# A change to a kernel

A Trainium2 kernel in raw Bass. Each change is traced through the code before it is run; then its result is given, and at the end why.

## The reference

~~~python
import numpy as np
import jax
import jax.numpy as jnp
def _softmax(x, axis=-1):
    return jax.nn.softmax(x, axis=axis)
def _gelu(x):
    return jax.nn.gelu(x, approximate=True)
def _silu(x):
    return jax.nn.silu(x)
def _sigmoid(x):
    return jax.nn.sigmoid(x)
def _layernorm(x, axis=-1, eps=1e-05):
    m = jnp.mean(x, axis=axis, keepdims=True)
    v = jnp.var(x, axis=axis, keepdims=True)
    return (x - m) / jnp.sqrt(v + eps)
def _scatter_add(tgt, idx, src, axis=0):
    return tgt.at[idx].add(src)
def _segment_sum(src, seg, n):
    return jax.ops.segment_sum(src, seg, n)
kernel_name = 'mk_seq_preln_d1_jaxref_r8_1cd66c'
def setup_inputs(seed: int=0):
    np.random.seed(seed)
    _w = jnp.asarray
    def _L0_attn_setup():
        import jax, jax.numpy as jnp
        import numpy as np
        B, S, D, H, L, F = (4, 256, 128, 16, 8, 512)
        DH = D // H
        def _ln(x, g, b):
            m = jnp.mean(x, axis=-1, keepdims=True)
            v = jnp.mean((x - m) ** 2, axis=-1, keepdims=True)
            return (x - m) * jax.lax.rsqrt(v + 1e-05) * g + b
        def _phi(t):
            return jax.nn.elu(t) + 1.0
        key = jax.random.key(seed)
        ks = jax.random.split(key, 12)
        s = 0.02
        n = jax.random.normal
        return {'x': n(ks[0], (B, S, D), jnp.float32), 'Wq': n(ks[1], (L, D, D), jnp.float32) * s, 'bq': jnp.zeros((L, D), jnp.float32), 'Wk': n(ks[2], (L, D, D), jnp.float32) * s, 'bk': jnp.zeros((L, D), jnp.float32), 'Wv': n(ks[3], (L, D, D), jnp.float32) * s, 'bv': jnp.zeros((L, D), jnp.float32), 'Wo': n(ks[4], (L, D, D), jnp.float32) * s, 'bo': jnp.zeros((L, D), jnp.float32), 'g1': jnp.ones((L, D), jnp.float32), 'be1': jnp.zeros((L, D), jnp.float32), 'g2': jnp.ones((L, D), jnp.float32), 'be2': jnp.zeros((L, D), jnp.float32), 'W1': n(ks[5], (L, D, F), jnp.float32) * s, 'c1': jnp.zeros((L, F), jnp.float32), 'W2': n(ks[6], (L, F, D), jnp.float32) * s, 'c2': jnp.zeros((L, D), jnp.float32), 'gf': jnp.ones((D,), jnp.float32), 'bef': jnp.zeros((D,), jnp.float32)}
    _L0_attn_in = _L0_attn_setup()
    def _L0_ffn_setup():
        import jax, jax.numpy as jnp
        import numpy as np
        E = 8
        K = 2
        D = 128
        H = 4 * D
        EPS = 1e-05
        TEMP = 1.5
        key = jax.random.key(seed)
        ks = jax.random.split(key, 6)
        B, T = (2, 256)
        x = jax.random.normal(ks[0], (B, T, D), dtype=jnp.float32)
        gamma = jnp.ones((D,), dtype=jnp.float32)
        beta = jnp.zeros((D,), dtype=jnp.float32)
        router_w = jax.random.normal(ks[1], (E, D), dtype=jnp.float32) * 0.02
        W1 = jax.random.normal(ks[2], (E, D, H), dtype=jnp.float32) * 0.02
        W2 = jax.random.normal(ks[3], (E, H, D), dtype=jnp.float32) * 0.02
        return {'x': x, 'gamma': gamma, 'beta': beta, 'router_w': router_w, 'W1': W1, 'W2': W2}
    _L0_ffn_in = _L0_ffn_setup()
    _d = {'L0_attn_x': _L0_attn_in['x'], 'L0_attn_Wq': _L0_attn_in['Wq'], 'L0_attn_bq': _L0_attn_in['bq'], 'L0_attn_Wk': _L0_attn_in['Wk'], 'L0_attn_bk': _L0_attn_in['bk'], 'L0_attn_Wv': _L0_attn_in['Wv'], 'L0_attn_bv': _L0_attn_in['bv'], 'L0_attn_Wo': _L0_attn_in['Wo'], 'L0_attn_bo': _L0_attn_in['bo'], 'L0_attn_g1': _L0_attn_in['g1'], 'L0_attn_be1': _L0_attn_in['be1'], 'L0_attn_g2': _L0_attn_in['g2'], 'L0_attn_be2': _L0_attn_in['be2'], 'L0_attn_W1': _L0_attn_in['W1'], 'L0_attn_c1': _L0_attn_in['c1'], 'L0_attn_W2': _L0_attn_in['W2'], 'L0_attn_c2': _L0_attn_in['c2'], 'L0_attn_gf': _L0_attn_in['gf'], 'L0_attn_bef': _L0_attn_in['bef'], 'L0_ffn_gamma': _L0_ffn_in['gamma'], 'L0_ffn_beta': _L0_ffn_in['beta'], 'L0_ffn_router_w': _L0_ffn_in['router_w'], 'L0_ffn_W1': _L0_ffn_in['W1'], 'L0_ffn_W2': _L0_ffn_in['W2']}
    _x0 = _d['L0_attn_x']
    _d['L0_attn_x'] = jax.random.normal(jax.random.fold_in(jax.random.key(seed), 1), (16, 256, 128), dtype=_x0.dtype)
    del _x0
    return _d
def reference(L0_attn_x, L0_attn_Wq, L0_attn_bq, L0_attn_Wk, L0_attn_bk, L0_attn_Wv, L0_attn_bv, L0_attn_Wo, L0_attn_bo, L0_attn_g1, L0_attn_be1, L0_attn_g2, L0_attn_be2, L0_attn_W1, L0_attn_c1, L0_attn_W2, L0_attn_c2, L0_attn_gf, L0_attn_bef, L0_ffn_gamma, L0_ffn_beta, L0_ffn_router_w, L0_ffn_W1, L0_ffn_W2):
    def _L0_attn_ref(x, Wq, bq, Wk, bk, Wv, bv, Wo, bo, g1, be1, g2, be2, W1, c1, W2, c2, gf, bef):
        import jax, jax.numpy as jnp
        import numpy as np
        B, S, D, H, L, F = (4, 256, 128, 16, 8, 512)
        DH = D // H
        def _ln(x, g, b):
            m = jnp.mean(x, axis=-1, keepdims=True)
            v = jnp.mean((x - m) ** 2, axis=-1, keepdims=True)
            return (x - m) * jax.lax.rsqrt(v + 1e-05) * g + b
        def _phi(t):
            return jax.nn.elu(t) + 1.0
        b, s, d = x.shape
        def layer(h, p):
            wq, bq_, wk, bk_, wv, bv_, wo, bo_, g1_, be1_, g2_, be2_, w1, c1_, w2, c2_ = p
            q = _phi((h @ wq + bq_).reshape(b, s, H, DH))
            k = _phi((h @ wk + bk_).reshape(b, s, H, DH))
            v = (h @ wv + bv_).reshape(b, s, H, DH)
            kv = jnp.einsum('bshd,bshm->bhdm', k, v)
            z = 1.0 / (jnp.einsum('bshd,bhd->bsh', q, k.sum(axis=1)) + 1e-06)
            att = jnp.einsum('bshd,bhdm,bsh->bshm', q, kv, z).reshape(b, s, d)
            h = h + att @ wo + bo_
            h = _ln(h, g1_, be1_)
            y = jax.nn.gelu(h @ w1 + c1_, approximate=False) @ w2 + c2_
            return (_ln(h + y, g2_, be2_), None)
        params = (Wq, bq, Wk, bk, Wv, bv, Wo, bo, g1, be1, g2, be2, W1, c1, W2, c2)
        h, _ = jax.lax.scan(layer, x, params)
        return _ln(h, gf, bef)
    def _L0_ffn_ref(x, gamma, beta, router_w, W1, W2):
        import jax, jax.numpy as jnp
        import numpy as np
        E = 8
        K = 2
        D = 128
        H = 4 * D
        EPS = 1e-05
        TEMP = 1.5
        res = x
        mu = jnp.mean(x, axis=-1, keepdims=True)
        var = jnp.mean(jnp.square(x - mu), axis=-1, keepdims=True)
        xn = (x - mu) * jax.lax.rsqrt(var + EPS) * gamma + beta
        logits = jnp.einsum('btd,ed->bte', xn, router_w)
        probs = jax.nn.softmax(logits / TEMP, axis=-1)
        w, idx = jax.lax.top_k(probs, K)
        wdense = jnp.sum(jax.nn.one_hot(idx, E, dtype=w.dtype) * w[..., None], axis=-2)
        h = jax.nn.silu(jnp.einsum('btd,edf->betf', xn, W1))
        y = jnp.einsum('betf,efd->betd', h, W2)
        out = jnp.einsum('bte,betd->btd', wdense, y)
        return out + res
    x = L0_attn_x
    x = x + _L0_attn_ref(_layernorm(x, axis=-1), L0_attn_Wq, L0_attn_bq, L0_attn_Wk, L0_attn_bk, L0_attn_Wv, L0_attn_bv, L0_attn_Wo, L0_attn_bo, L0_attn_g1, L0_attn_be1, L0_attn_g2, L0_attn_be2, L0_attn_W1, L0_attn_c1, L0_attn_W2, L0_attn_c2, L0_attn_gf, L0_attn_bef)
    x = x + _L0_ffn_ref(_layernorm(x, axis=-1), L0_ffn_gamma, L0_ffn_beta, L0_ffn_router_w, L0_ffn_W1, L0_ffn_W2)
    return x
_drawn_inputs = setup_inputs
def setup_inputs(seed=0):
    import zlib
    import numpy as np
    out = dict(_drawn_inputs(seed))
    spreads = {'L0_attn_bq': (0.0, 2.0),
     'L0_attn_bk': (0.0, 2.0),
     'L0_attn_bv': (0.0, 0.1),
     'L0_attn_bo': (0.0, 0.1),
     'L0_attn_g1': (1.0, 0.2),
     'L0_attn_be1': (0.0, 0.1),
     'L0_attn_g2': (1.0, 0.2),
     'L0_attn_be2': (0.0, 0.1),
     'L0_attn_c1': (0.0, 0.1),
     'L0_attn_c2': (0.0, 0.1),
     'L0_attn_gf': (1.0, 0.2),
     'L0_attn_bef': (0.0, 0.1),
     'L0_ffn_gamma': (1.0, 0.6),
     'L0_ffn_beta': (0.0, 0.8)}
    factors = {'L0_attn_Wq': 153.253,
     'L0_attn_Wk': 102.48,
     'L0_ffn_router_w': 8.0,
     'L0_ffn_W1': 8.0,
     'L0_ffn_W2': 8.0}
    for name, (base, spread) in spreads.items():
        noise = np.random.default_rng([zlib.crc32(name.encode()), seed]).standard_normal(out[name].shape)
        drawn = base * np.exp(spread * noise) if base else spread * noise
        out[name] = jnp.asarray(drawn.astype(out[name].dtype))
    for name, factor in factors.items():
        out[name] = (out[name] * factor).astype(out[name].dtype)
    return out
~~~

## The kernel

This version passes the check below. Parts that the changes do not touch are left out, as marked.

~~~python
from contextlib import ExitStack
import numpy as np
import concourse.bass as bass
from concourse import mybir
F32 = mybir.dt.float32
F32R = mybir.dt.float32r
ALU = mybir.AluOpType
ACT = mybir.ActivationFunctionType
AX = mybir.AxisListType
P = 128
LAYERS = 8
EXPERTS = 8
HEADS, HEAD = 16, 8
FF = 4
HALVES = 8
T = 4
# ... lines 17 to 22 left out
DEN_EPS = 1e-6
INV_TEMP = 1.0 / 1.5
KVW = P + HEADS
# ... lines 26 to 30 left out
C_GAMMA, C_BETA = 72, 73
# ... lines 32 to 59 left out
ROWS = 8
R_GIN, R_BIN, R_BO = 0, 1, 2
R_G1, R_B1, R_C2 = 3, 4, 5
R_BK = 6
def wait(eng, sem, count):
    if not isinstance(count, int) or count > 0:
        eng.wait_ge(sem, count)
# ... lines 67 to 70 left out
def upto(l, s, h, per=1, base=0):
    return l * (HALVES * per) + per * (2 * s + h + 1 + base)
# ... lines 73 to 87 left out
    return HALVES + 2 * sum(k < LAYERS - 1 for k, _ in ORDER[:i]) + h + 1
def flipped_upto(l, s, h):
    return flips_upto(l * SLOTS + s, h)
def input_upto(l, s, h):
    l, p = ORDER[l * SLOTS + s]
    return flips_upto(ORDER.index((l - 1, p)), h) if l else 2 * p + h + 1
def banks_upto(l, s):
    i = l * SLOTS + s
    while ORDER[i][0] == LAYERS - 1:
        i -= 1
    return flips_upto(i, 1)
def build(nc, x, rows, cols, wqkv, wo, w1, w2, router, out):
    ctx = ExitStack()
    with ctx:
        def sb(name, shape, dt=F32):
# ... lines 103 to 114 stand in the diff
        xt_lo = sb("xt_lo", [P, HALVES, N], F32R)
# ... lines 116 to 121 stand in the diff
        row = sb("row", [P, 2, ROWS, P])
        col = sb("col", [P, C_END])
        bq_neg = sb("bq_neg", [P, LAYERS])
        bq_one = sb("bq_one", [P, LAYERS])
        raw_qkv = sb("raw_qkv", [P, QKV])
        raw_w1 = sb("raw_w1", [P, N])
        scaled_qkv = sb("scaled_qkv", [P, QKV])
        scaled_w1 = sb("scaled_w1", [P, N])
        third_w1 = sb("third_w1", [P, N])
        next_qkv = sb("next_qkv", [P, 2, QKV], F32R)
        this_qkv = sb("this_qkv", [P, 2, QKV], F32R)
        next_w1 = sb("next_w1", [P, 2, N], F32R)
        this_w1 = sb("this_w1", [P, 2, N], F32R)
        this_wo = sb("this_wo", [P, P])
        this_w2 = sb("this_w2", [P, FF, P])
# ... lines 137 to 140 left out
        two = range(2)
        eq = [sb(f"eq{h}", [P, N]) for h in two]
        heads = sb("heads", [P, EXPERTS, N])
        qt = [heads[:, h, :] for h in two]
        kt = [sb(f"kt{h}", [P, T, P]) for h in two]
        ek = [heads[:, 2 + h, :].rearrange("p (t n) -> p t n", t=T) for h in two]
        v = [sb(f"v{h}", [P, T, VW]) for h in two]
        kv = [sb(f"kv{h}", [P, 2, KVW]) for h in two]
        den = [sb(f"den{h}", [P, T, HEADS]) for h in two]
        rec = [sb(f"rec{h}", [P, T, HEADS]) for h in two]
        att = [heads[:, 4 + h, :].rearrange("p (t n) -> p t n", t=T) for h in two]
        att_t = [heads[:, 6 + h, :] for h in two]
        w2_all = heads[:, :, :].rearrange("p e (c n) -> p e c n", c=FF)
        s1 = [sb(f"s1{h}", [P, T, P]) for h in two]
        s2 = [sb(f"s2{h}", [P, T, P]) for h in two]
        x1_hi = [sb(f"x1_hi{h}", [P, N], F32R) for h in two]
        x1_lo = [sb(f"x1_lo{h}", [P, N], F32R) for h in two]
        res_f = [sb(f"res_f{h}", [P, T, P]) for h in two]
        hid = [sb(f"hid{h}", [P, FF, N]) for h in two]
# ... lines 160 to 186 left out
        offset = [sb(f"offset{k}", [P, 2 * T, EXPERTS]) for k in two]
# ... lines 188 to 233 left out
        end_gin, end_bin, end_g1 = row[:, 0:1, R_BO, :], row[:, 0:1, R_C2, :], row[:, 1:2, R_BO, :]
        def x_t(k):
            return eq[k][:, 0:P]
        def y_slot(k):
            if k < 2 * T:
                return kt[k // T][:, k % T, :]
            if k < 4 * T:
                return hid[(k // T) % 2][:, 1, (k % T) * P:(k % T + 1) * P]
            return res_f[(k // T) % 2][:, k % T, :]
        def loaded(u, k):
            return (xt_hi, xt_lo)[k][:, u].bitcast(F32).rearrange("p (t n) -> p t n", t=T)
        x_in = [sem(f"x_in{u}") for u in range(HALVES)]
        col_in, row_in, router_in = sem("col_in"), sem("row_in"), sem("router_in")
        raw_in, last_in = sem("raw_in"), sem("last_in")
        qkv_in, wo_in, w1_in, w2_in = sem("qkv_in"), sem("wo_in"), sem("w1_in"), sem("w2_in")
        out_done = sem("out_done")
        pool_passed, act_passed, dve_passed, sp_passed = (
            sem(n) for n in ("pool_passed", "act_passed", "dve_passed", "sp_passed"))
        const_step, const_done, rows_summed = sem("const_step"), sem("const_done"), sem("rows_summed")
        qkv_scaled, qkv_split = sem("qkv_scaled"), sem("qkv_split")
        w1_scaled, w1_split = sem("w1_scaled"), sem("w1_split")
        gain_done, gain1_done = sem("gain_done"), sem("gain1_done")
# ... lines 256 to 262 stand in the diff
        den_done, rec_done, att_done = sem("den_done"), sem("rec_done"), sem("att_done")
        s1_done, stat1_done, mv1_done, x1_done, x1_lo_done = (sem(n) for n in ("s1_done", "stat1_done", "mv1_done", "x1_done", "x1_lo_done"))
        s2_done, stat2_done, mv2_done, x2_done, xt_lo_done = (sem(n) for n in ("s2_done", "stat2_done", "mv2_done", "x2_done", "xt_lo_done"))
        var1_done, pow1_done, rstd1_done = sem("var1_done"), sem("pow1_done"), sem("rstd1_done")
        var2_done, pow2_done, rstd2_done = sem("var2_done"), sem("pow2_done"), sem("rstd2_done")
        resf_mul, resf_done, resa_mul, resa_done = (sem(n) for n in ("resf_mul", "resf_done", "resa_mul", "resa_done"))
        offset_done, mv0_done, std0_done, outer_done, bef_in = (
            sem(n) for n in ("offset_done", "mv0_done", "std0_done", "outer_done", "bef_in"))
        p_step, mvg_done, std_done, fin_ready = (sem(n) for n in ("p_step", "mvg_done", "std_done", "fin_ready"))
        xn_done, xrow_done, fin_scaled = sem("xn_done"), sem("xrow_done"), sem("fin_scaled")
        ft_mm, xnt_done = sem("ft_mm"), sem("xnt_done")
        r_prep, rb_mm, rb_done, r_mm, r_sub, r_ex, r_step = (
            sem(n) for n in ("r_prep", "rb_mm", "rb_done", "r_mm", "r_sub", "r_ex", "r_step"))
        member_done, count_done, rank_mm, over_done, slot_done, table_done = (
            sem(n) for n in ("member_done", "count_done", "rank_mm", "over_done", "slot_done", "table_done"))
# ... lines 278 to 288 left out
        def times(k, ring, n):
            return (n - k + ring - 1) // ring if n > k else 0
# ... lines 291 to 295 left out
        block = ctx.enter_context(nc.Block())
        @block.sync
        def _(sp):
# ... lines 299 to 324 left out
            def load_rows(l, ring):
                if not isinstance(l, int) or l > 1:
                    wait_apart(sp, resf_done, l * 8 - 8, sp_passed)
                    wait_apart(sp, v_done, l * 8 - 8, sp_passed)
                sp.dma_start(row[:, ring:ring + 1].rearrange("p l r n -> p (l r n)"),
# ... lines 330 to 340 left out
            def layer(l, ring):
                load_raw(l + 1)
                set_w1(l)
                load_rows(l + 1, 1 - ring)
# ... lines 345 to 348 left out
            def load_end_rows():
                for kind, to, summed in ((R_GIN, end_gin, LAST), (R_BIN, end_bin, LAST), (R_G1, end_g1, LAYERS)):
                    wait(sp, rows_summed, summed * 8)
                    sp.dma_start(to, rows[LAYERS:LAYERS + 1, kind * P:(kind + 1) * P].rearrange("l n -> (l n)")
                                 .partition_broadcast(P).unsqueeze(1)).then_inc(last_in, 16)
            def fill(first):
                if isinstance(first, int) and first == 0:
                    sp.wait_ge(const_done, 1)
                sp.dma_start(xs.rearrange("(n p) c -> p n c", p=P)[:, bass.ds(first, FILL)],
                             pad[:, :, :].to_broadcast([P, FILL, XW])).then_inc(filled, 16)
# ... lines 359 to 409 left out
            def load_results(u):
# ... lines 411 to 416 left out
                for k in two:
# ... lines 418 to 425 left out
                if b >= N_BLOCKS - 2 - EARLY and b < N_BLOCKS - 2:
                    load_results(b - N_BLOCKS + 2 + EARLY)
            for u in range(EARLY - 2):
                store(u)
            for u in range(EARLY, HALVES):
                load_results(u)
            for u in range(EARLY - 2, HALVES):
                store(u)
            sp.wait_ge(out_done, 16 * HALVES)
        @block.gpsimd
        def _(pool):
            g = nc.gpsimd
            g.memset(ident[:, :], 0.0).then_inc(const_step, 1)
            g.memset(mask[:, :], 1.0).then_inc(const_step, 1)
# ... lines 440 to 445 stand in the diff
            g.affine_select(out=ident[:, :], in_=ident[:, :], compare_op=ALU.not_equal, fill=1.0, base=0,
                            pattern=[[-1, P]], channel_multiplier=1).then_inc(const_step, 1)
            same = mask[:, 0:P].rearrange("p (a b) -> p a b", b=HEAD)
            g.affine_select(out=same, in_=same, compare_op=ALU.is_ge, fill=0.0, base=0,
                            pattern=[[-HEAD, HEADS], [0, HEAD]], channel_multiplier=1).then_inc(const_step, 1)
            memb = mask[:, P:KVW]
            g.affine_select(out=memb, in_=memb, compare_op=ALU.is_ge, fill=0.0, base=0,
                            pattern=[[-HEAD, HEADS]], channel_multiplier=1).then_inc(const_step, 1)
            pool.wait_ge(const_step, 10)
            g.affine_select(out=same, in_=same, compare_op=ALU.is_ge, fill=0.0, base=HEAD - 1,
                            pattern=[[HEAD, HEADS], [0, HEAD]], channel_multiplier=-1).then_inc(const_step, 1)
            g.affine_select(out=memb, in_=memb, compare_op=ALU.is_ge, fill=0.0, base=HEAD - 1,
                            pattern=[[HEAD, HEADS]], channel_multiplier=-1).then_inc(const_step, 1)
            for e in range(EXPERTS):
# ... lines 460 to 539 left out
            def rows_of(kind, ring):
                return row[:, ring:ring + 1, kind, :].to_broadcast([P, T, P])
            def sum_rows(l, ring):
                wait(pool, row_in, l * 16 + 16)
                for kind, other in ((R_BIN, R_BO), (R_B1, R_C2)):
                    r = row[:, ring, kind, :]
                    g.tensor_tensor(r, r, row[:, ring, other, :], ALU.add).then_inc(rows_summed, 4)
# ... lines 547 to 556 left out
            def scale_resid(l, s, h):
# ... lines 558 to 560 left out
                r = end_gin.to_broadcast([P, T, P]) if final(l, s) else rows_of(R_GIN, (layer_at(l, s) + 1) % 2)
# ... lines 562 to 564 left out
            def offset_resid(l, s, h):
                u = half_at(l, s, h)
                r = end_bin.to_broadcast([P, T, P]) if final(l, s) else rows_of(R_BIN, (layer_at(l, s) + 1) % 2)
# ... lines 568 to 595 left out
            def offset_input(u):
# ... lines 597 to 599 left out
                g.tensor_tensor(x_all[:, u], x_all[:, u], bef[:, :].unsqueeze(1).to_broadcast([P, T, P]),
# ... lines 601 to 616 left out
            def slot(l, ring, s, first, last):
# ... lines 618 to 653 left out
                if s == 1 and not last:
                    sum_rows(l + 1, 1 - ring)
# ... lines 656 to 699 left out
        def _(act):
            a = nc.scalar
            def load_table(func, column, loaded, count):
                wait(act, loaded, count)
                a.activation(warm[:, column:column + 1], ones[:, 0:1], func).then_inc(loaded, 1)
            def phi_q(l, s, h):
                of = layer_at(l, s)
                if begins_layer(l, s) and h == 0:
                    wait(act, bias_done, of * 8 + 8)
                wait(act, q_mm, upto(l, s, h))
                wait_apart(act, qt_done, upto(l, s - 1, h), act_passed)
                a.activation(eq[h][:, :], ps(3 * h), ACT.Relu, bias=bq_neg[:, bass.ds(of, 1)], scale=-1.0).then_inc(q_rel, 1)
                wait(act, q_rel, upto(l, s, h))
                a.activation(eq[h][:, :], eq[h][:, :], ACT.Exp, scale=-1.0).then_inc(q_exp, 1)
# ... lines 714 to 722 stand in the diff
                a.activation(x1_hi[h][:, :], ps(7 if h == 0 else 0), ACT.Copy).then_inc(x1_hi_done, 1)
            def gelu(l, s, h):
                lw = layer_at(l, s)
                if l == 0:
                    wait(act, resa_done, HALVES)
                for c in range(FF):
                    if c == 0:
                        wait(act, w2_mm, upto(l, s - 1, h))
                    wait_apart(act, w1_mm, upto(l, s, h, per=FF) - (FF - 1 - c), act_passed)
                    a.activation(hid[h][:, c, :], ps(3 + h + c), ACT.Gelu,
                                 bias=col[:, bass.ds(lw * FF + (C_C1 + c), 1)]).then_inc(hid_done, 1)
            def copy_att(l, s, h):
                wait(act, attt_mm, upto(l, s, h))
                wait(act, wo_mm, upto(l, s - 1, h))
                a.activation(att_t[h][:, :], ps(2 * h), ACT.Copy).then_inc(attt_sb, 1)
            def split_xt(l, s, h):
                wait(act, t2_mm, flipped_upto(l, s, h))
                wait(act, kvp_mm, upto(l, s, h))
                a.activation(xt_hi[:, half_at(l, s, h)], ps(4 + h), ACT.Copy).then_inc(xt_hi_done, 1)
            def scale_rows(i, src, dst, tile_sem):
                for t in range(T):
                    ins = a.activation(dst[:, t, :], src[:, t, :], ACT.Identity, bias=shift[i][:, t:t + 1],
                                       scale=rstd[i][:, t:t + 1])
                ins.then_inc(tile_sem, 1)
            def feature_rows(u):
                act.wait_ge(ft_mm, u + 1)
                wait(act, r_mm, u // 2)
                a.activation(xn_t[u % 2][:, :], ps(flip_bank(u)), ACT.Copy).then_inc(xnt_done, 1)
# ... lines 751 to 756 left out
            def last_norm2(s, h):
                act.wait_ge(rstd2_done, upto(LAST, s, h, base=8))
                for t in range(T):
                    at = h * T + t
                    ins = a.activation(s2[h][:, t, :], s2[h][:, t, :], ACT.Identity, bias=g_shift[s][:, at:at + 1],
                                       scale=g_std[s][:, at:at + 1])
# ... lines 763 to 766 left out
            def start_split(u):
                wait(act, t2_mm, u + 1)
                a.activation(xt_hi[:, u], ps(START_BANK[u]), ACT.Copy).then_inc(xt_hi_done, 1)
# ... lines 770 to 777 left out
            def slot(l, s, first, last):
# ... lines 779 to 816 left out
                load_table(ACT.Exp, 1, exp_table, l * SLOTS + s)
# ... lines 818 to 822 left out
            def token_tiles(u, tiles):
# ... lines 824 to 827 left out
                for t in tiles:
                    a.activation(xrow[u % XROW][:, 0, t, 0:P], x_all[:, u, t, :], ACT.Identity,
                                 bias=n_shift[p][:, at + t:at + t + 1], scale=n_std[p][:, at + t:at + t + 1]
# ... lines 831 to 837 left out
            def keep_sum(u):
                p, at = u // 2, (u % 2) * T
                act.wait_ge(fin_ready, p + 1)
                for t in range(T):
                    ins = a.activation(x_all[:, u, t, :], x_all[:, u, t, :], ACT.Identity,
                                       bias=g_shift[p][:, at + t:at + t + 1], scale=g_one[p][:, at + t:at + t + 1])
                ins.then_inc(fin_scaled, 1)
            def exponentials(p):
                act.wait_ge(r_sub, p + 1)
                a.activation(ex[:, :, :], rel[:, :, :], ACT.Exp, scale=INV_TEMP).then_inc(r_ex, 1)
            def silu(b):
                act.wait_ge(up_mm, b + 1)
                wait(act, down_mm, b - 1)
                a.activation(hid[b % 2][:, 0, :], ps(4 + b % 2), ACT.Silu).then_inc(up_done, 1)
            def block_features(b):
                act.wait_ge(xf_mm, b + 1)
                wait(act, up_mm, b - 1)
                a.activation(x_t(b % 2), ps(2)[:, 0:P], ACT.Identity, bias=col[:, C_BETA:C_BETA + 1],
                             scale=col[:, C_GAMMA:C_GAMMA + 1]).then_inc(x_t_done, 1)
# ... lines 857 to 909 left out
                    keep_sum((b - 61) // 2)
        @block.vector
        def _(dve):
            d = nc.vector
            stats = [0]
            def moments(i, src, stats, mvs, count):
                for t in range(T):
                    ins = d.bn_stats(stat[i][:, t, :], src[:, t, :])
                ins.then_inc(stats, 1)
                wait_apart(dve, stats, count, dve_passed)
                for t in range(T):
                    ins = d.bn_aggr(mv[i][:, t, :], stat[i][:, t, :])
                ins.then_inc(mvs, 1)
            def keys_values(l, s, h):
# ... lines 924 to 941 stand in the diff
                d.scalar_tensor_tensor(out=qt[h][:, :], in0=ps(3 * h), scalar=bq_one[:, bass.ds(layer_at(l, s), 1)],
# ... lines 943 to 950 stand in the diff
                src = ps(1 + h).rearrange("p (q n) -> p q n", q=2)
                d.tensor_tensor(kv[h][:, :, 0:P], src[:, :, 0:P],
                                mask[:, 0:P].unsqueeze(1).to_broadcast([P, 2, P]), ALU.mult)
                d.tensor_tensor(kv[h][:, :, P:KVW], src[:, :, P:P + 1].to_broadcast([P, 2, HEADS]),
                                mask[:, P:KVW].unsqueeze(1).to_broadcast([P, 2, HEADS]), ALU.mult).then_inc(kv_done, 1)
# ... lines 956 to 973 stand in the diff
                wait(dve, resa_done, resid_upto(l, s, h))
                wait(dve, t1_mm, upto(l, s - 1, h))
                wait(dve, resf_mul, upto(l, s - 1, h))
                d.tensor_tensor(s1[h][:, :, :], ps(7 - h).rearrange("p (t n) -> p t n", t=T), res_a[:, u],
                                ALU.add).then_inc(s1_done, 1)
            def moments1(l, s, h):
                wait(dve, s1_done, upto(l, s, h))
                wait(dve, rstd1_done, upto(l, s - 1, h))
                moments(h, s1[h], stat1_done, mv1_done, upto(l, s, h))
            def lo_x1(l, s, h):
                wait(dve, x1_hi_done, upto(l, s, h))
                wait(dve, w1_mm, upto(l, s - 1, h, per=FF))
                d.tensor_tensor(x1_lo[h][:, :], ps(7 if h == 0 else 0), x1_hi[h][:, :].bitcast(F32),
                                ALU.subtract).then_inc(x1_lo_done, 1)
            def add_res2(l, s, h):
# ... lines 989 to 996 left out
                d.tensor_tensor(s2[h][:, :, :], ps(down_bank(l, s, h)).rearrange("p (t n) -> p t n", t=T),
                                res_f[h][:, :, :], ALU.add).then_inc(s2_done, 1)
            def moments2(l, s, h):
                wait(dve, s2_done, upto(l, s, h))
                wait(dve, rstd2_done, upto(l, s - 1, h, base=8))
                moments(2 + h, s2[h], stat2_done, mv2_done, upto(l, s, h, base=8))
            def low_part(u, b):
                d.tensor_tensor(xt_lo[:, u], ps(b), xt_hi[:, u].bitcast(F32), ALU.subtract).then_inc(xt_lo_done, 1)
            def lo_xt(l, s, h):
                wait(dve, xt_hi_done, flipped_upto(l, s, h))
                low_part(half_at(l, s, h), 4 + h)
            def biases(l, ring):
                wait(dve, bias_mm, l * 8 + 8)
                wait(dve, row_in, l * 16 + 16)
                b = ps(1)
# ... lines 1012 to 1018 stand in the diff
                                       op0=ALU.add, op1=ALU.add)
                d.tensor_tensor(c1, b[:, 260:260 + FF], c1, ALU.add).then_inc(bias_done, 8)
            def start(u):
                dve.wait_ge(x_in[u], 16)
                moments(2 + u, x_all[:, u], stat2_done, mv2_done, u + 1)
            def start_lo(u):
                wait(dve, xt_hi_done, u + 1)
                low_part(u, START_BANK[u])
            start(0)
            start(1)
            dve.wait_ge(qkv_split, 4)
            d.tensor_tensor(this_qkv[:, 1, :], raw_qkv[:, :], this_qkv[:, 0, :].bitcast(F32),
                            ALU.subtract).then_inc(qkv_split, 4)
            start(2)
# ... lines 1033 to 1044 left out
            def half_moments(k, u, src, mvs):
                p, at = u // 2, (u % 2) * T
                for t in range(T):
                    ins = d.bn_stats(f_stat[k][:, at + t, :], src[:, u, t, :])
# ... lines 1049 to 1063 left out
            def last_inv(s):
                dve.wait_ge(mv2_done, upto(LAST, s, 1, base=8))
                for h in two:
# ... lines 1067 to 1105 left out
            def slot(l, ring, s, first, last):
# ... lines 1107 to 1158 left out
                if s == 2 and not last:
                    biases(l + 1, 1 - ring)
                if s == 2 and last:
                    dve.wait_ge(rb_mm, 1)
                    d.tensor_copy(r_bias[:, :, :], ps(1)[:, 0:2 * EXPERTS].rearrange("p (k e) -> p k e", k=2)
# ... lines 1164 to 1182 left out
            def last_residual(u):
                dve.wait_ge(x2_done, upto(LAST, u // 2, u % 2, base=8))
                link(d.tensor_tensor(res_a[:, u], s2[u % 2][:, :, :], end_gin.to_broadcast([P, T, P]), ALU.mult))
                d.tensor_tensor(res_a[:, u], res_a[:, u], end_bin.to_broadcast([P, T, P]), ALU.add).then_inc(z_done, 1)
                dve.wait_ge(z_done, u - T + 1)
            def over_experts(x):
                return x.unsqueeze(2).to_broadcast([P, 2 * T, EXPERTS])
            def logits(p):
# ... lines 1191 to 1194 left out
                link(d.tensor_tensor(offset[k][:, :, :], over_experts(n_shift[p][:, :]),
                                     r_bias[:, 1:2, :].to_broadcast([P, 2 * T, EXPERTS]), ALU.mult))
                link(d.tensor_tensor(offset[k][:, :, :], offset[k][:, :, :],
                                     r_bias[:, 0:1, :].to_broadcast([P, 2 * T, EXPERTS]), ALU.add))
                dve.wait_ge(r_mm, p + 1)
                link(d.tensor_tensor(raw[:, :, :], ps(1)[:, 0:2 * T * EXPERTS].rearrange("p (t e) -> p t e", t=2 * T),
# ... lines 1201 to 1204 left out
            def choose(src, k):
                link(d.scalar_tensor_tensor(out=key[:, :, :], in0=src, scalar=0.0,
                                            in1=order[:, :].unsqueeze(1).to_broadcast([P, 2 * T, EXPERTS]),
# ... lines 1208 to 1230 left out
            def slots(p):
# ... lines 1232 to 1234 left out
                rank = ps(1)[:, 2 * T * EXPERTS:4 * T * EXPERTS].rearrange("p (t e) -> p t e", t=2 * T)
                link(d.tensor_tensor(place[:, :, :], rank,
                                     region[GROUP_OF[p]][:, :].unsqueeze(1).to_broadcast([P, 2 * T, EXPERTS]), ALU.add))
                for k in two:
# ... lines 1239 to 1243 left out
                count = ps(1)[0:1, 4 * T * EXPERTS:4 * T * EXPERTS + EXPERTS]
                d.tensor_tensor(over[:, :, 0:many], count.unsqueeze(2).to_broadcast([1, EXPERTS, many]),
                                least.unsqueeze(1).to_broadcast([1, EXPERTS, many]), ALU.is_gt if ends else ALU.is_ge
# ... lines 1247 to 1260 left out
            def table(p):
# ... lines 1262 to 1268 left out
                link(d.tensor_tensor(summed[:, :, :], upto_e[:, :, :],
                                     n_blocks[:, :].unsqueeze(1).to_broadcast([1, EXPERTS, EXPERTS]), ALU.mult))
# ... lines 1271 to 1276 left out
                link(d.tensor_tensor(past[:, 0:n, :], numbers[:, 0:n].unsqueeze(2).to_broadcast([1, n, EXPERTS]),
                                     bounds[:, 1:EXPERTS + 1].unsqueeze(1).to_broadcast([1, n, EXPERTS]), ALU.is_ge))
                link(d.tensor_tensor(moved[:, 0:n, :], past[:, 0:n, :],
                                     delta[:, :].unsqueeze(1).to_broadcast([1, n, EXPERTS]), ALU.mult))
# ... lines 1281 to 1295 left out
            def block_result(b):
# ... lines 1297 to 1300 left out
                d.tensor_scalar(y_slot(b % YB), ps(6 + b % 2)[:, 0:P], xblk[b % RING][:, P + 1:P + 2], None,
# ... lines 1302 to 1327 left out
            for h in two:
# ... lines 1329 to 1392 left out
        def _(pe):
            t_ = nc.tensor
            def three(out_, a_hi, a_lo, b_hi, b_lo):
                t_.matmul(out_, a_hi, b_hi, start=True, stop=False)
                t_.matmul(out_, a_hi, b_lo, start=False, stop=False)
                return t_.matmul(out_, a_lo, b_hi, start=False, stop=True)
            def project(l, s, h, first, last):
# ... lines 1400 to 1409 left out
                three(ps(3 * h), qkv[:, 0, 0:P], qkv[:, 1, 0:P], xt_hi[:, u], xt_lo[:, u]).then_inc(q_mm, 1)
# ... lines 1411 to 1416 left out
                for t in range(T):
                    b = ps((1, 4)[h] + t // 2)[:, (t % 2) * 256:(t % 2) * 256 + 256]
                    tile = slice(t * P, (t + 1) * P)
                    ins = three(b, xt_hi[:, u, tile], xt_lo[:, u, tile], qkv[:, 0, P:QKV], qkv[:, 1, P:QKV])
                ins.then_inc(kvp_mm, 1)
            def key_value(l, s, h):
                wait(pe, k_done, upto(l, s, h))
                wait(pe, v_done, upto(l, s, h))
                for q in two:
                    for t in two:
                        ins = t_.matmul(ps(1 + h)[:, q * 256:q * 256 + P + 1], kt[h][:, 2 * q + t, :],
                                        v[h][:, 2 * q + t, 0:P + 1], start=t == 0, stop=t == 1)
                ins.then_inc(kvm_mm, 1)
            def attention(l, s, h, first):
                wait(pe, kv_done, upto(l, s, h))
                wait(pe, qt_done, upto(l, s, h))
                if h == 0:
                    wait(pe, x1_lo_done, upto(l, s - 1, 1))
# ... lines 1435 to 1441 stand in the diff
                for t in range(T):
                    ins = t_.transpose(ps(b)[:, t * P:(t + 1) * P], src[:, t, :], ident[:, :])
                return ins
            def flips(u):
                pe.wait_ge(outer_done, u + 1)
                if u < 2:
                    pe.wait_ge(v_done, upto(LAST, 3, 1))
                elif u < 4:
                    pe.wait_ge(hid_done, upto(LAST, 3, 1, per=FF))
                elif u < 6:
                    pe.wait_ge(s2_done, upto(LAST, 3, 1))
                if u >= 2:
                    pe.wait_ge(xnt_done, u - 1)
                flip(flip_bank(u), x_all[:, u]).then_inc(ft_mm, 1)
            def flip_att(l, s, h):
                wait(pe, att_done, upto(l, s, h))
                flip(2 * h, att[h]).then_inc(attt_mm, 1)
            def out_proj(l, s, h):
# ... lines 1460 to 1463 left out
                wait(pe, attt_sb, upto(l, s, h))
                wait(pe, hid_done, upto(l, s - 1, 1, per=FF) - h)
                for t in range(T):
                    ins = t_.matmul(ps(7 - h)[:, t * P:(t + 1) * P], att_t[h][:, t * P:(t + 1) * P], o[:, :],
# ... lines 1468 to 1474 left out
            def ff_up(l, s, h, between=None):
# ... lines 1476 to 1483 left out
                for c in range(FF):
# ... lines 1485 to 1491 left out
                    three(ps(3 + h + c), up[:, 0, chunk], up[:, 1, chunk], x1_hi[h][:, :], x1_lo[h][:, :]
# ... lines 1493 to 1495 left out
            def ff_down(l, s, h, between=None):
# ... lines 1497 to 1503 left out
                for t in range(T):
                    for c in range(FF):
                        ins = t_.matmul(ps(down_bank(l, s, h))[:, t * P:(t + 1) * P], hid[h][:, c, t * P:(t + 1) * P],
# ... lines 1507 to 1514 left out
            def bias_products(l):
# ... lines 1516 to 1519 left out
                b = ps(1)
                t_.matmul(b[:, 0:2 * P], boff[:, :], raw_qkv[:, P:QKV], start=True, stop=True)
                t_.matmul(b[:, 256:257], raw_qkv[:, 0:P], col[:, bass.ds(l + C_BIN, 1)], start=True, stop=True)
                for c in range(FF):
                    ins = t_.matmul(b[:, 260 + c:261 + c], raw_w1[:, c * P:(c + 1) * P], col[:, bass.ds(l + C_B1, 1)],
                                    start=True, stop=True)
                ins.then_inc(bias_mm, 8)
            def router_bias():
                pe.wait_ge(r_prep, 2)
                t_.matmul(ps(1)[:, 0:EXPERTS], boff[:, :], r_raw[:, :], start=True, stop=True)
                t_.matmul(ps(1)[:, EXPERTS:2 * EXPERTS], ones[:, :], r_sc[:, :], start=True, stop=True).then_inc(rb_mm, 1)
            pe.wait_ge(const_done, 1)
            def start(u):
# ... lines 1533 to 1535 left out
                elif u >= 6:
                    pe.wait_ge(v_done, 2)
# ... lines 1538 to 1588 left out
            def router_product(p):
                pe.wait_ge(xnt_done, 2 * p + 2)
                wait(pe, over_done, p)
                if p == 0:
                    pe.wait_ge(att_done, upto(LAST, 3, 0))
                for j in range(2 * T):
                    ins = t_.matmul(ps(1)[:, j * EXPERTS:(j + 1) * EXPERTS],
                                    xn_t[j // T][:, j % T * P:(j % T + 1) * P], r_sc[:, :], start=True, stop=True)
                ins.then_inc(r_mm, 1)
            def rank(p):
# ... lines 1599 to 1604 left out
                for j in range(2 * T):
                    place_of = ps(1)[:, (2 * T + j) * EXPERTS:(2 * T + j + 1) * EXPERTS]
                    last = j == 0 and begins
                    ins = t_.matmul(place_of, earlier[:, :], member[:, j, :], start=True, stop=last)
                    for i in range(j):
                        ins = t_.matmul(place_of, ones_bf[:, :], member[:, i, :], start=False,
                                        stop=begins and i == j - 1)
                    if not begins:
                        ins = t_.matmul(place_of, ones_bf[:, :], counted_bf[p - 1][:, :], start=False, stop=True)
                pe.wait_ge(count_done, p + 1)
                t_.matmul(ps(1)[:, 4 * T * EXPERTS:4 * T * EXPERTS + EXPERTS], ones_bf[:, :],
                          counted_bf[p][:, :], start=True, stop=True).then_inc(rank_mm, 1)
            def flip_block(b):
                pe.wait_ge(block_in[b % RING], 32 * (b // RING + 1))
                if b == 0:
                    pe.wait_ge(attt_sb, upto(LAST, 3, 1))
                wait(pe, x_t_done, b)
                t_.transpose(ps(2)[:, 0:P], xblk[b % RING][:, 0:P], ident[:, :]).then_inc(xf_mm, 1)
            def block_up(b):
# ... lines 1624 to 1627 left out
                for c in range(FF):
                    ins = t_.matmul(ps(4 + b % 2)[:, c * P:(c + 1) * P], w1_slot(b % RING)[:, c * P:(c + 1) * P],
                                    x_t(b % 2), start=True, stop=True)
                ins.then_inc(up_mm, 1)
            def block_down(b):
# ... lines 1633 to 1641 left out
                for c in range(FF):
                    ins = t_.matmul(ps(6 + b % 2)[:, 0:P], hid[b % 2][:, 0, c * P:(c + 1) * P],
# ... lines 1644 to 1709 left out
~~~

## The check

Each version is built for the chip and then run in the instruction-level simulator with its race detector on. The run must end, and the outputs must be finite and agree with the reference within bounds. A version can fail by a data race, a semaphore race, a deadlock, NaN or inf, wrong values, a read of memory that it has not written, or a refusal by the build. The simulator fills memory that was never written with NaN and refuses most reads of bytes that still belong to an earlier tile.

## Change 1, to the kernel above

~~~diff
--- before.py
+++ after.py
@@ -103,12 +103,11 @@
             return ctx.enter_context(nc.sbuf_tensor(name, shape, dt))
         def sem(name):
             return ctx.enter_context(nc.semaphore(name))
-        bank = [ctx.enter_context(nc.psum_tensor("ps01", [P, 2, 512], F32)),
-                ctx.enter_context(nc.psum_tensor("ps23", [P, 2, 512], F32)),
-                ctx.enter_context(nc.psum_tensor("ps45", [P, 2, 512], F32)),
-                ctx.enter_context(nc.psum_tensor("ps67", [P, 2, 512], F32))]
+        psum = ctx.enter_context(nc.psum_tensor("psum", [P, 8, 512], F32))
         def ps(b):
-            return bank[b // 2][:, b % 2, :]
+            return psum[:, b, :]
+        def pair_tiles(b):
+            return psum[:, b:b + 2, :].rearrange("p b (t n) -> p (b t) n", t=2)
         x_all = sb("x_all", [P, HALVES, T, P])
         res_a = sb("res_a", [P, HALVES, T, P])
         xt_hi = sb("xt_hi", [P, HALVES, N], F32R)
@@ -116,6 +115,7 @@
         ident = sb("ident", [P, P])
         mask = sb("mask", [P, KVW])
         neg_half = sb("neg_half", [P, T])
+        neg_one = sb("neg_one", [P, 1])
         ones = sb("ones", [P, P])
         warm = sb("warm", [P, 2])
         order = sb("order", [P, EXPERTS])
@@ -256,7 +256,7 @@
         boff_done, bias_mm, bias_done = sem("boff_done"), sem("bias_mm"), sem("bias_done")
         q_mm, kvp_mm, kvm_mm, att_mm, attt_mm = (sem(n) for n in ("q_mm", "kvp_mm", "kvm_mm", "att_mm", "attt_mm"))
         wo_mm, t1_mm, w1_mm, w2_mm, t2_mm = (sem(n) for n in ("wo_mm", "t1_mm", "w1_mm", "w2_mm", "t2_mm"))
-        q_rel, q_exp, k_rel, k_exp, attt_sb = (sem(n) for n in ("q_rel", "q_exp", "k_rel", "k_exp", "attt_sb"))
+        q_rel, q_exp, k_exp, attt_sb = (sem(n) for n in ("q_rel", "q_exp", "k_exp", "attt_sb"))
         exp_table, gelu_table = sem("exp_table"), sem("gelu_table")
         x1_hi_done, hid_done, xt_hi_done = sem("x1_hi_done"), sem("hid_done"), sem("xt_hi_done")
         kt_done, v_done, qt_done, k_done, kv_done = (sem(n) for n in ("kt_done", "v_done", "qt_done", "k_done", "kv_done"))
@@ -440,6 +440,7 @@
             g.memset(order[:, :], 1.0).then_inc(const_step, 1)
             g.memset(ones[:, :], 1.0).then_inc(const_step, 1)
             g.memset(neg_half[:, :], -0.5).then_inc(const_step, 1)
+            g.memset(neg_one[:, :], -1.0)
             for h in two:
                 g.memset(v[h][:, :, P:VW], 1.0).then_inc(const_step, 1)
             pool.wait_ge(const_step, 7)
@@ -714,9 +715,7 @@
             def phi_k(l, s, h):
                 wait(act, kt_done, upto(l, s, h))
                 wait(act, k_done, upto(l, s - 1, h))
-                a.activation(ek[h][:, :, :], kt[h][:, :, :], ACT.Relu, scale=-1.0).then_inc(k_rel, 1)
-                wait(act, k_rel, upto(l, s, h))
-                a.activation(ek[h][:, :, :], ek[h][:, :, :], ACT.Exp, scale=-1.0).then_inc(k_exp, 1)
+                a.activation(ek[h][:, :, :], kt[h][:, :, :], ACT.Exp, bias=neg_one[:, 0:1]).then_inc(k_exp, 1)
             def split_x1(l, s, h):
                 wait(act, t1_mm, upto(l, s, h))
                 wait(act, w1_mm, upto(l, s - 1, h, per=FF))
@@ -924,18 +923,11 @@
                 ring = layer_at(l, s) % 2
                 wait(dve, kvp_mm, upto(l, s, h))
                 wait(dve, kvm_mm, upto(l, s - 1, h))
-                for half in two:
-                    b = (1, 4)[h] + half
-                    src = ps(b).rearrange("p (t n) -> p t n", t=2)
-                    ins = d.tensor_tensor(kt[h][:, 2 * half:2 * half + 2, :], src[:, :, 0:P],
-                                          row[:, ring, R_BK:R_BK + 1, :].to_broadcast([P, 2, P]), ALU.add)
-                ins.then_inc(kt_done, 1)
-                for half in two:
-                    b = (1, 4)[h] + half
-                    src = ps(b).rearrange("p (t n) -> p t n", t=2)
-                    ins = d.tensor_tensor(v[h][:, 2 * half:2 * half + 2, 0:P], src[:, :, P:2 * P],
-                                          row[:, ring, R_BK + 1:R_BK + 2, :].to_broadcast([P, 2, P]), ALU.add)
-                ins.then_inc(v_done, 1)
+                src = pair_tiles((1, 4)[h])
+                d.tensor_tensor(kt[h][:, :, :], src[:, :, 0:P],
+                                row[:, ring, R_BK:R_BK + 1, :].to_broadcast([P, T, P]), ALU.add).then_inc(kt_done, 1)
+                d.tensor_tensor(v[h][:, :, 0:P], src[:, :, P:2 * P],
+                                row[:, ring, R_BK + 1:R_BK + 2, :].to_broadcast([P, T, P]), ALU.add).then_inc(v_done, 1)
             def queries(l, s, h):
                 wait(dve, q_exp, upto(l, s, h))
                 wait(dve, att_mm, upto(l, s - 1, h))
@@ -943,8 +935,8 @@
                                        in1=eq[h][:, :], op0=ALU.add, op1=ALU.max).then_inc(qt_done, 1)
             def keys(l, s, h):
                 wait(dve, k_exp, upto(l, s, h))
-                d.scalar_tensor_tensor(out=kt[h][:, :, :], in0=kt[h][:, :, :], scalar=1.0,
-                                       in1=ek[h][:, :, :], op0=ALU.add, op1=ALU.max).then_inc(k_done, 1)
+                d.scalar_tensor_tensor(out=kt[h][:, :, :], in0=ek[h][:, :, :], scalar=1.0,
+                                       in1=kt[h][:, :, :], op0=ALU.min, op1=ALU.max).then_inc(k_done, 1)
             def mask_kv(l, s, h):
                 wait(dve, kvm_mm, upto(l, s, h))
                 wait(dve, att_mm, upto(l, s - 1, h))
@@ -956,18 +948,15 @@
             def attend(l, s, h):
                 wait(dve, att_mm, upto(l, s, h))
                 wait(dve, attt_mm, upto(l, s - 1, h))
-                src = bank[h][:, :, 0:2 * KVW].rearrange("p b (t n) -> p b t n", t=2)
-                d.tensor_scalar(den[h][:, :, :].rearrange("p (b t) c -> p b t c", b=2), src[:, :, :, P:KVW], DEN_EPS, None,
-                                ALU.add).then_inc(den_done, 1)
+                src = pair_tiles(2 * h)
+                d.tensor_scalar(den[h][:, :, :], src[:, :, P:KVW], DEN_EPS, None, ALU.add).then_inc(den_done, 1)
                 wait(dve, den_done, upto(l, s, h))
                 d.reciprocal(rec[h][:, :, :], den[h][:, :, :]).then_inc(rec_done, 1)
                 wait(dve, rec_done, upto(l, s, h))
-                for b in two:
-                    ins = d.tensor_tensor(
-                        att[h][:, 2 * b:2 * b + 2, :].rearrange("p t (a c) -> p t a c", c=HEAD),
-                        src[:, b, :, 0:P].rearrange("p t (a c) -> p t a c", c=HEAD),
-                        rec[h][:, 2 * b:2 * b + 2, :].unsqueeze(3).to_broadcast([P, 2, HEADS, HEAD]), ALU.mult)
-                ins.then_inc(att_done, 1)
+                d.tensor_tensor(att[h][:, :, :].rearrange("p t (a c) -> p t a c", c=HEAD),
+                                src[:, :, 0:P].rearrange("p t (a c) -> p t a c", c=HEAD),
+                                rec[h][:, :, :].unsqueeze(3).to_broadcast([P, T, HEADS, HEAD]), ALU.mult
+                                ).then_inc(att_done, 1)
             def add_res1(l, s, h):
                 u = half_at(l, s, h)
                 wait(dve, wo_mm, upto(l, s, h))
@@ -1012,7 +1001,9 @@
                 kvb = row[:, ring, R_BK:R_BK + 2, :]
                 bq = col[:, bass.ds(l + C_BQ, 1)]
                 c1 = col[:, bass.ds(l * FF + C_C1, FF)]
-                d.tensor_tensor(kvb, b[:, 0:2 * P].rearrange("p (a b) -> p a b", a=2), kvb, ALU.add)
+                d.scalar_tensor_tensor(out=kvb[:, 0, :], in0=b[:, 0:P], scalar=1.0, in1=kvb[:, 0, :],
+                                       op0=ALU.add, op1=ALU.add)
+                d.tensor_tensor(kvb[:, 1, :], b[:, P:2 * P], kvb[:, 1, :], ALU.add)
                 d.scalar_tensor_tensor(out=bq_neg[:, bass.ds(l, 1)], in0=b[:, 256:257], scalar=-1.0, in1=bq,
                                        op0=ALU.mult, op1=ALU.subtract)
                 d.scalar_tensor_tensor(out=bq_one[:, bass.ds(l, 1)], in0=b[:, 256:257], scalar=1.0, in1=bq,
@@ -1435,7 +1426,7 @@
                 else:
                     wait(pe, hid_done, upto(l, s - 1, 0, per=FF) - 3)
                 for t in range(T):
-                    ins = t_.matmul(bank[h][:, t // 2, (t % 2) * KVW:(t % 2 + 1) * KVW], qt[h][:, t * P:(t + 1) * P],
+                    ins = t_.matmul(pair_tiles(2 * h)[:, t, 0:KVW], qt[h][:, t * P:(t + 1) * P],
                                     kv[h][:, t // 2, :], start=True, stop=True)
                 ins.then_inc(att_mm, 1)
             def flip(b, src):
~~~

### Trace

1. The diff in order.
 - PSUM: four two-bank tensors become one `psum` [P, 8, 512]. `ps(b)` picks a bank and `pair_tiles(b)` views banks b and b+1 as four 256-column tiles.
 - New SBUF tile `neg_one` [P, 1], 4 bytes per partition.
 - Semaphore `k_rel` is dropped.
 - GpSimd gains a memset of `neg_one` to -1.0 with no increment.
 - `phi_k`: Relu then Exp becomes one Exp over `kt` with bias `neg_one`, written into `ek`.
 - `keys_values`: four VectorE adds become two, over banks (1,2) or (4,5).
 - `keys`: `max(kt + 1, ek)` becomes `max(min(ek, 1), kt)`.
 - `attend`: reads through `pair_tiles(2 * h)`, with a single multiply.
 - `biases`: the key row gains +1; key and value rows are now two instructions.
 - `attention`: matmul outputs move to `pair_tiles(2 * h)[:, t, 0:KVW]`.

2. The view. "p b (t n) -> p (b t) n" with t=2 gives n=256. The b step is 512 and the t step 256, so (b t) merges into one step of 256 with count 4. Tile 0 is columns 0–255 of bank b, tile 1 columns 256–511, and tiles 2 and 3 repeat this in bank b+1. Partitions stay in dim 0. Under the old layout banks 1 and 2 lay in different tensors; one tensor now spans both.

3. `keys_values`. PE writes tile t at `ps((1, 4)[h] + t // 2)`, columns `(t % 2) * 256` onward. For h=0, t=3 that is bank 2, columns 256–511, which is `pair_tiles(1)[:, 3]`. For h=1, t=0 it is bank 4, column 0. Keys read 0:128 and values 128:256, both [P, 4, 128]. Only one PSUM tensor input appears per instruction; the other is `row` in SBUF. `kvp_mm` increments on the last matmul, and the Trainium skill's TensorE page says matmuls complete in program order, so both banks are full when the wait passes. This place closes.

4. `attention` and `attend`. KVW is 128+16=144. Old columns were 0–143 and 144–287; new ones are 0–143 and 256–399, inside one bank. Could the new columns 288–399 overwrite live data? For h=0 the banks are 0 and 1. Bank 0 held q, which `wait(pe, qt_done, ...)` releases, and then the flipped x1 of the previous slot, which `split_x1` and `lo_x1` read and `wait(pe, x1_lo_done, ...)` releases. Bank 1 held kv at 0–128 and 256–384, released by `wait(pe, kv_done, ...)`. For h=1 the banks are 2 and 3, with kv in bank 2 and q in bank 3, under the same two waits, and then in bank 3 the previous slot's first `ff_up` chunk of half 0, which `gelu` reads and `wait(pe, hid_done, ...)` releases. `attend` reads 128:144 for the denominators and 0:128 for the products at the same tile step. Both shapes are [P, 4, ...], and `den` is [P, T, 16]. Each matmul is a lone `start=True, stop=True` group, so clearing written bits harms no open group.

5. `neg_one`. Its memset carries no increment, and `pool.wait_ge(const_step, 7)` still counts ident, mask, order, ones, neg_half and two v memsets: seven. Can ACT read it too early? The memset stands before both v memsets, which increment on completion. Each Q7 core serves its own 16 partitions of every instruction in order, so a core has finished `neg_one` before it finishes its share of a v memset. The v memset's increment needs all eight cores. The pool's wait for 7 precedes the mask work, PE does `pe.wait_ge(const_done, 1)`, and `phi_k` waits on `kt_done`, which follows `kvp_mm` from PE. The line that increments `const_done` is left out; on the printed chain the read is ordered. A [P, 1] fp32 bias pointer is a legal ACT operand.

6. `biases`. `in0=b[:, 0:P], scalar=1.0, in1=kvb[:, 0, :]` with add, add yields product + 1 + bk. The value row gets no 1. `bias_done` comes on a later VectorE instruction, as before. Every layer's key row passes through this function by the printed call `biases(l + 1, 1 - ring)`; the call for layer 0 lies in left-out lines. So `kt` now holds k+1, where k is the pre-activation.

7. Algebra of the new phi. `ek` = exp(kt - 1) = exp(k). `keys` gives max(min(exp(k), 1), k + 1). At k = -2: max(0.135, -1) = 0.135. At k = 3: max(min(20.1, 1), 4) = 4. Both agree with elu(k)+1. In exact terms the result is right for every k.

8. Ordering around `phi_k`. Removed with Relu is the wait on `k_rel`, needed only for the in-place chain in `ek`. The single Exp reads `kt` after `kt_done` and writes `ek` after the previous `k_done`. `keys` waits for `k_exp`, then rewrites `kt` elementwise in place. No ordering is lost.

9. Range of the intermediate. What bounds the argument of Exp now? Formerly it was `exp(-relu(-k))`, at most exp(0)=1. Now it is exp(k) for positive k as well, and `min` acts only after `ek` is written. The inputs decide the size. `Wk` is normal times 0.02 times 102.48, a spread of about 2.05. The first layer's rows are layer-normalised, with 128 features of unit variance, so k has spread about 2.05·√128 ≈ 23.2, plus `bk` of spread 2. fp32 exp overflows above about 88.7, which is 3.8 spreads. One layer holds 16·256·128 = 524288 keys; at an upper tail of about 7e-5, some 35 of them exceed that bound. Later layers have like scale, since g2 is near 1.

10. Consequence. For such a key, k = 95 say, exp is about 1.8e41, beyond 3.4e38, so `ek` becomes +inf. `keys` then takes min(inf, 1)=1 and max(1, 96)=96, so the output stays finite. No inf·0 follows and no NaN forms from it. Yet the inf has been written into `heads` on the way to the output, and the old Relu that prevented it is gone. The query path keeps Relu, so it stays bounded.

11. Weighing. Bank layout, orderings and phi algebra close on printed lines. The forecast is an inf on the way: `ek` overflows in the first layer on every schedule with these input scales. What remains uncertain is whether the check objects to an inf that the next instruction clamps; if it does not, final values would be correct.

Verdict before the run: it produces NaN or inf (chance of passing: 33 in 100).

### Result

The version produced NaN or inf.

~~~text
NonfiniteError: dt.float32@kt0_set:[[512, 128], [1, 512]]_acted has 2 nonfinite elements, 0.0030517578125%
~~~

## Trying a fix

Steps 9 and 10 found this: the unclamped Exp in `phi_k` overflows. The message's `kt0_set` points to its input `kt[0]`, 128 by 512 values, and 2 of 65536 are the printed 0.00305%. The argument must be capped before Exp; `min` in `keys` comes too late.

~~~diff
--- before.py
+++ after.py
@@ -257,5 +257,5 @@
         q_mm, kvp_mm, kvm_mm, att_mm, attt_mm = (sem(n) for n in ("q_mm", "kvp_mm", "kvm_mm", "att_mm", "attt_mm"))
         wo_mm, t1_mm, w1_mm, w2_mm, t2_mm = (sem(n) for n in ("wo_mm", "t1_mm", "w1_mm", "w2_mm", "t2_mm"))
-        q_rel, q_exp, k_exp, attt_sb = (sem(n) for n in ("q_rel", "q_exp", "k_exp", "attt_sb"))
+        q_rel, q_exp, k_cap, k_exp, attt_sb = (sem(n) for n in ("q_rel", "q_exp", "k_cap", "k_exp", "attt_sb"))
         exp_table, gelu_table = sem("exp_table"), sem("gelu_table")
         x1_hi_done, hid_done, xt_hi_done = sem("x1_hi_done"), sem("hid_done"), sem("xt_hi_done")
@@ -714,7 +714,7 @@
                 a.activation(eq[h][:, :], eq[h][:, :], ACT.Exp, scale=-1.0).then_inc(q_exp, 1)
             def phi_k(l, s, h):
-                wait(act, kt_done, upto(l, s, h))
+                wait(act, k_cap, upto(l, s, h))
                 wait(act, k_done, upto(l, s - 1, h))
-                a.activation(ek[h][:, :, :], kt[h][:, :, :], ACT.Exp, bias=neg_one[:, 0:1]).then_inc(k_exp, 1)
+                a.activation(ek[h][:, :, :], ek[h][:, :, :], ACT.Exp, bias=neg_one[:, 0:1]).then_inc(k_exp, 1)
             def split_x1(l, s, h):
                 wait(act, t1_mm, upto(l, s, h))
@@ -929,4 +929,6 @@
                 d.tensor_tensor(v[h][:, :, 0:P], src[:, :, P:2 * P],
                                 row[:, ring, R_BK + 1:R_BK + 2, :].to_broadcast([P, T, P]), ALU.add).then_inc(v_done, 1)
+                wait(dve, kt_done, upto(l, s, h))
+                d.tensor_scalar(ek[h][:, :, :], kt[h][:, :, :], 1.0, None, ALU.min).then_inc(k_cap, 1)
             def queries(l, s, h):
                 wait(dve, q_exp, upto(l, s, h))
~~~

`ek` now holds min(k + 1, 1), so Exp with bias -1 sees at most 0 and gives at most about 1, still in one activation. The wait on `kt_done` orders VectorE's read; the `kvm_mm` wait orders its write after the previous `keys`. `k_cap` takes the place of the dropped `k_rel`, with no new SBUF. The remaining risk is VectorE writing this part of `heads`, should left-out lines guard it only for ScalarE, or a second fault hidden until now. Chance of passing: 84 in 100.

The patched version passed the check.

The run confirms that capping the argument before the Exp cures the overflow, and that the cap on VectorE, its wait on `kt_done` and the `k_cap` count pass together; the version was not run on a chip. The single Exp, merged reads and PSUM views stay. The price is one more VectorE instruction per half, and the `ALU.min` in `keys` is now left with almost nothing to clamp. `phi_q` already bounds its argument by Relu.

## Why change 1 failed

The check refuses a nonfinite result of an activation at the activation that makes it, whatever the next instruction does with it; that rule comes from the message. Before the change the pair `ACT.Relu, scale=-1.0` and `ACT.Exp, scale=-1.0` kept the exponent at or below 0.

By the code a chip would likely not be harmed: +inf or a large saturated value both become 1 under `min`, and `max` with k+1 is right. That was not run. If so, the patch removes the overflow that the check refuses and leaves a chip's final keys the same up to rounding.

The trace in hindsight. Steps 9 and 10 decided it and hold. The estimate of some 35 keys in a layer is about 4 per half, and the message shows 2 in one half, which fits. The result settles the doubt of step 11: the check does object to an inf that the next instruction would clamp. The patched version keeps the bank views, the shifted key row and the uncounted `neg_one` memset, and passes with them. Step 5 rested partly on the left-out increment of `const_done`, and step 6 on the left-out layer 0 call. Step 9's remark on later layers was a guess that the message does not test.

To carry over. When a clamp is moved from before an Exp to after it, size the unclamped argument from the input scales against 88.7, since this check faults the inf at the activation even where the final value is right.
